# A change to a kernel

A Trainium2 kernel in Tile. Each change is traced through the code before it is run; then its result is given, and at the end why.

## The kernel

This version passes the check below. Parts that the changes do not touch are left out, as marked.

~~~python
from contextlib import ExitStack
import concourse.bass as bass
import concourse.tile as tile
from concourse import mybir
from concourse.masks import make_identity
from concourse._compat import with_exitstack
F32 = mybir.dt.float32
I32 = mybir.dt.int32
AF = mybir.ActivationFunctionType
ALU = mybir.AluOpType
AX = mybir.AxisListType
PSUM = bass.MemoryType.PSUM
DRAM = bass.MemoryType.DRAM
P = 128
NB = 4
NC = 4
NS = 16
CN = NC * NS
CH = 10
KCONV = 4
SL = CH + 1
TW = 20
TM = TW + 1
NE = 8
CAPACITY = int(1.5 * 4 * 512 * 2 / NE)
S_CW, S_CB, S_BDT, S_D, S_NW, S_AL, S_RS = 0, 16, 20, 24, 28, 30, 94
S_ALL = 95
@with_exitstack
def mamba_then_moe(ctx, tc, x, w_in, w_dt, w_bc, w_out, small, w_r, w1, b1, w2, b2, out, capacity=CAPACITY):
    nc = tc.nc
    B, L, DM = x.shape
    KM = DM // P
    G = B // NB
    NTOK = B * L
    NT = NTOK // P
    HF = w1.shape[2]
    NH = HF // P
    NSLOT = NE * capacity
    dram = ctx.enter_context(tc.tile_pool(name="dram", bufs=1, space=DRAM))
    x1_d = dram.tile([NTOK, DM], F32, tag="x1_d", name="x1_d")
    lg_d = dram.tile([NTOK, NE], F32, tag="lg_d", name="lg_d")
    ein_d = dram.tile([NSLOT, DM], F32, tag="ein_d", name="ein_d")
    eo_d = dram.tile([NSLOT, DM], F32, tag="eo_d", name="eo_d")
    const = ctx.enter_context(tc.tile_pool(name="const", bufs=1))
    ident = const.tile([P, P], F32, tag="ident", name="ident")
    make_identity(nc, ident)
    ones = const.tile([P, P], F32, tag="ones", name="ones")
    nc.gpsimd.memset(ones, 1.0)
    tri = const.tile([P, P], F32, tag="tri", name="tri")
# ... lines 50 to 54 left out
    desc = const.tile([P, NE], F32, tag="desc", name="desc")
    for e in range(NE):
        nc.gpsimd.memset(desc[:, e : e + 1], float(NE - e))
    eps_ln = const.tile([P, 1], F32, tag="eps_ln", name="eps_ln")
    nc.gpsimd.memset(eps_ln, 1e-5)
    gates = const.tile([P, 2, NT], F32, tag="gates", name="gates")
    slot_g = const.tile([P, 2, NT], I32, tag="slot_g", name="slot_g")
    carry = const.tile([P, NE], F32, tag="carry", name="carry")
    nc.gpsimd.memset(carry, 0.0)
    ps_mm = ctx.enter_context(tc.tile_pool(name="ps_mm", bufs=2, space=PSUM))
    def routing(g, route, rows):
        N = NT // 2
        t0 = g * N
        lg = route.tile([P, N, NE], F32, tag="lg", name=f"lg_{g}")
# ... lines 69 to 71 left out
        def wide(v):
            return v.unsqueeze(2).to_broadcast([P, N, NE])
        descb = desc.unsqueeze(1).to_broadcast([P, N, NE])
        def small_tile(tag):
            return route.tile([P, N], F32, tag=tag, name=f"{tag}_{g}")
        def big_tile(tag):
            return route.tile([P, N, NE], F32, tag=tag, name=f"{tag}_{g}")
# ... lines 79 to 105 left out
        flat = both.rearrange("p i e -> p (i e)")
        within = ps_mm.tile([P, 512], F32, tag="mm", name=f"within_{g}")
        total = ps_mm.tile([P, 512], F32, tag="mm", name=f"total_{g}")
        nc.tensor.matmul(within[:, : N * NE], tri, flat, start=True, stop=True)
        nc.tensor.matmul(total[:, : N * NE], ones, flat, start=True, stop=True)
        tot = route.tile([P, NE, N], F32, tag="tot", name=f"tot_{g}")
# ... lines 112 to 115 left out
        keep_on = route.tile([P, NE, N], F32, tag="keep_on", name=f"keep_on_{g}")
        nc.vector.memset(keep_on, 1.0)
        nc.vector.memset(keep_on[:, :, 0:1], 0.0)
        incl = route.tile([P, NE, N], F32, tag="incl", name=f"incl_{g}")
# ... lines 120 to 137 left out
        slot_s = route.tile([P, 2, N], I32, tag="slot_s", name=f"slot_s_{g}")
# ... lines 139 to 157 left out
        for i in range(N):
            row = rows.tile([P, DM], F32, tag="row", name=f"row_{g}_{i}")
# ... lines 160 to 169 left out
    with ExitStack() as mctx:
        wpool = mctx.enter_context(tc.tile_pool(name="wpool", bufs=1))
        big = mctx.enter_context(tc.tile_pool(name="big", bufs=1))
        pU = mctx.enter_context(tc.tile_pool(name="pU", bufs=4))
        p1 = mctx.enter_context(tc.tile_pool(name="p1", bufs=1))
        p2 = mctx.enter_context(tc.tile_pool(name="p2", bufs=2))
        dbc = mctx.enter_context(tc.tile_pool(name="dbc", bufs=3, space=DRAM))
        ps_u = mctx.enter_context(tc.tile_pool(name="ps_u", bufs=1, space=PSUM))
        ps_b = mctx.enter_context(tc.tile_pool(name="ps_b", bufs=1, space=PSUM))
        ps_y = mctx.enter_context(tc.tile_pool(name="ps_y", bufs=1, space=PSUM))
        ps_n = mctx.enter_context(tc.tile_pool(name="ps_n", bufs=1, space=PSUM))
        zero = p2.tile([P, DM], F32, tag="v", name="zero")
# ... lines 182 to 190 left out
        sm = wpool.tile([P, S_ALL], F32, tag="sm", name="sm")
        nc.sync.dma_start(out=sm, in_=small)
        w_in_sb = wpool.tile([P, KM, 2 * NC * P], F32, tag="w_in", name="w_in_sb")
        nc.sync.dma_start(out=w_in_sb, in_=w_in.rearrange("(k p) o -> p k o", p=P))
        w_dt_sb = wpool.tile([P, NC, NC * P], F32, tag="w_dt", name="w_dt_sb")
        nc.sync.dma_start(out=w_dt_sb, in_=w_dt.rearrange("(k p) o -> p k o", p=P))
        w_bc_sb = wpool.tile([P, NC, 48], F32, tag="w_bc", name="w_bc_sb")
        nc.sync.dma_start(out=w_bc_sb, in_=w_bc.rearrange("(k p) o -> p k o", p=P))
        w_out_sb = wpool.tile([P, NC, DM], F32, tag="w_out", name="w_out_sb")
        nc.sync.dma_start(out=w_out_sb, in_=w_out.rearrange("(k p) o -> p k o", p=P))
        w_r_sb = wpool.tile([P, KM, NE], F32, tag="w_r", name="w_r_sb")
        nc.sync.dma_start(out=w_r_sb, in_=w_r.rearrange("(k p) o -> p k o", p=P))
        brow = wpool.tile([P, P], F32, tag="brow", name="brow")
# ... lines 204 to 207 left out
        hd = wpool.tile([P, NC], F32, tag="hd", name="hd")
        def column(value, tag):
            t = wpool.tile([P, 1], F32, tag=tag, name=tag)
            nc.gpsimd.memset(t, value)
            return t
# ... lines 213 to 217 left out
        mhalf = wpool.tile([P, NB], F32, tag="mhalf", name="mhalf")
        nc.gpsimd.memset(mhalf, -0.5)
        bound = wpool.tile([P, P], F32, tag="bound", name="bound")
        nc.gpsimd.memset(bound, 1.0 / 400.0)
        a16 = wpool.tile([P, CN], F32, tag="a16", name="a16")
        nc.scalar.activation(a16, sm[:, S_AL : S_AL + CN], AF.Tanh, scale=0.5 / (5.0 + 1e-8))
        nc.scalar.activation(a16, a16, AF.Exp, scale=10.0)
        nc.vector.tensor_scalar(a16, a16, -0.5 / (8.0 + 1e-8), None, ALU.mult)
        scl = wpool.tile([P, 1], F32, tag="scl", name="scl")
# ... lines 227 to 235 left out
        taps = wpool.tile([P, NC * KCONV, P], F32, tag="taps", name="taps")
        for i in range(NC * KCONV):
            nc.vector.tensor_scalar(taps[:, i, :], ident, sm[:, S_CW + i : S_CW + i + 1], None, ALU.mult)
        NDA = 8
        dAs = []
        for i in range(NDA):
            d = big.tile([P, NS * NB, SL], F32, tag=f"dA{i}", name=f"dA{i}")
# ... lines 243 to 245 left out
        for i in range(2):
            t = wpool.tile([48, TW // CH, G, NB, SL], F32, tag=f"cst{i}", name=f"cst{i}")
            nc.vector.memset(t, 1.0)
            cst.append(t)
        windows = [(tb, min(TM, L - tb), min(TW, L - tb)) for tb in range(0, L, TW)]
        NW = len(windows)
        QW = TW // CH * G * NC
        todo = []
        def at(time, what, *args):
            todo.append((time, len(todo), what, args))
        def view(t, n, T):
            return t[:, : n * B * T].rearrange("p (c t b) -> p c t b", c=n, b=B)
        W = [dict() for _ in windows]
        units = {}
        def mm(name):
            return ps_mm.tile([P, 512], F32, tag="mm", name=name)
        hist = (KCONV - 1) * B
        def tiles_of(w):
            S = B * windows[w][1]
            return [(lo, min(P, S - lo)) for lo in range(0, S, P)]
        def load(w):
            tb, T, ny = windows[w]
            W[w]["xt"] = []
            for lo, R in tiles_of(w):
                xt = p2.tile([P, DM], F32, tag="xt", name=f"xt_{w}_{lo}", bufs=3)
                nc.sync.dma_start(
                    out=xt[:R],
                    in_=x[:, tb + lo // B : tb + (lo + R) // B, :].rearrange("b t d -> t b d"),
                )
                W[w]["xt"].append(xt)
        def rms(w, step):
            r = W[w]
            if step == 0:
                r["xn"], r["ss"] = [], []
            for i, (lo, R) in enumerate(tiles_of(w)):
                if step == 0:
                    xn = p2.tile([P, DM], F32, tag="xn", name=f"xn_{w}_{lo}", bufs=2)
                    ss = p2.tile([P, 1], F32, tag="ss", name=f"ss_{w}_{lo}")
                    nc.scalar.activation(xn[:R], r["xt"][i][:R], AF.Square, accum_out=ss[:R])
                    r["xn"].append(xn)
                    r["ss"].append(ss)
                ss, xn = r["ss"][i], r["xn"][i]
                if step == 1:
                    nc.gpsimd.tensor_scalar(ss[:R], ss[:R], 1.0 / DM, 1e-6, ALU.mult, ALU.add)
                    nc.gpsimd.tensor_tensor(ss[:R], ss[:R], mhalf[:R, 0:1], ALU.pow)
                if step == 2:
                    nc.vector.tensor_scalar(xn[:R], r["xt"][i][:R], ss[:R], None, ALU.mult)
        def turn(w):
            r = W[w]
            S = B * windows[w][1]
            r["ptr"] = ptr = mm(f"ptr_{w}")
            for i, (lo, R) in enumerate(tiles_of(w)):
                for k in range(KM):
                    nc.tensor.transpose(
                        ptr[:, k * S + lo : k * S + lo + R],
                        r["xn"][i][:R, k * P : (k + 1) * P], ident[:R, :R],
                    )
        def turned(w):
            r = W[w]
            S = B * windows[w][1]
            r["xnT"] = xnT = p2.tile([P, KM * B * TM], F32, tag="xnT", name=f"xnT_{w}")
            for k in range(KM):
                nc.scalar.activation(
                    xnT[:, k * S : (k + 1) * S], r["ptr"][:, k * S : (k + 1) * S], AF.Copy,
                    scale=sm[:, S_NW + k : S_NW + k + 1],
                )
        def project(w, half):
            r = W[w]
            S = B * windows[w][1]
            r["pp", half] = pp = mm(f"pp_{w}_{half}")
            for i in range(2):
                o = 2 * half + i
# ... lines 318 to 324 left out
        def branch(w, half):
            r = W[w]
            S = B * windows[w][1]
            if half == 0:
                r["xb"] = xb = p1.tile([P, NC, hist + TM * B], F32, tag="xb", name=f"xb_{w}")
                if w == 0:
                    nc.gpsimd.memset(xb[:, :, 0:hist], 0.0)
                else:
                    nc.gpsimd.tensor_copy(xb[:, :, 0:hist], W[w - 1]["xh"])
            nc.scalar.copy(
                r["xb"][:, 2 * half : 2 * half + 2, hist : hist + S],
                r["pp", half][:, : 2 * S].rearrange("p (c x) -> p c x", c=2),
            )
            if half == 1 and w + 1 < NW:
                r["xh"] = p2.tile([P, NC, hist], F32, tag="xh", name=f"xh_{w}")
                nc.gpsimd.tensor_copy(r["xh"], r["xb"][:, :, TW * B : TW * B + hist])
        def gate(w, half):
            r = W[w]
            S = B * windows[w][1]
            if half == 0:
                r["sg"] = p2.tile([P, NC * B * TM], F32, tag="sg", name=f"sg_{w}")
            cut = r["sg"][:, half * 2 * S : (half + 1) * 2 * S]
            pp = r["pp", 2 + half]
            nc.scalar.activation(cut, pp[:, : 2 * S], AF.Tanh, scale=0.5)
            nc.vector.scalar_tensor_tensor(cut, cut, 1.0, pp[:, : 2 * S], ALU.add, ALU.mult)
        def convolve(w, c):
            r = W[w]
            S = B * windows[w][1]
            if c % 2 == 0:
                r["pc"] = mm(f"pc_{w}_{c}")
            out_c = r["pc"][:, c % 2 * S : (c % 2 + 1) * S]
            for k in range(KCONV):
                nc.tensor.matmul(
                    out_c, taps[:, c * KCONV + k, :], r["xb"][:, c, k * B : k * B + S],
                    start=(k == 0), stop=False,
                )
            nc.tensor.matmul(
                out_c, brow, ident[:, c : c + 1].to_broadcast([P, S]), start=False, stop=True
            )
        def convolved(w, half):
            r = W[w]
            S = B * windows[w][1]
            if half == 0:
                r["xc"] = p1.tile([P, NC * B * TM], F32, tag="xc", name=f"xc_{w}")
            cut = r["xc"][:, half * 2 * S : (half + 1) * 2 * S]
            nc.scalar.activation(cut, r["pc"][:, : 2 * S], AF.Tanh, scale=0.5)
            nc.vector.scalar_tensor_tensor(
                cut, cut, 1.0, r["pc"][:, : 2 * S], ALU.add, ALU.mult
            )
        def find_bc(w):
            r = W[w]
            S = B * windows[w][1]
            r["pb"] = pb = mm(f"pb_{w}")
            for k in range(NC):
                nc.tensor.matmul(
                    pb[:48, :S], w_bc_sb[:, k, :], r["xc"][:, k * S : (k + 1) * S],
                    start=(k == 0), stop=(k == NC - 1),
                )
        def spread_bc(w):
            tb, T, ny = windows[w]
            r = W[w]
            S = B * T
            nch = (ny + CH - 1) // CH
            pbv = r["pb"][:48, :S].rearrange("p (t g b) -> p g b t", g=G, b=NB)
            cs = cst[w % 2]
            r["b_d"] = dbc.tile([TW // CH, G, NS, NB, CH], F32, tag="b_d", name=f"b_d_{w}")
            r["c_d"] = dbc.tile([TW // CH, G, NS, NB, SL], F32, tag="c_d", name=f"c_d_{w}")
# ... lines 392 to 407 left out
            if w == 0:
                b0 = p1.tile([NS, B], F32, tag="b0", name="b0")
                nc.scalar.copy(b0, r["pb"][:NS, :B])
                b0_d = dbc.tile([NS, B], F32, tag="b0_d", name="b0_d")
                nc.sync.dma_start(out=b0_d, in_=b0)
                r["b0"] = p1.tile([P, NS, B], F32, tag="b0b", name="b0b")
# ... lines 414 to 417 left out
        def skip_of(w, c):
            r = W[w]
            S = B * windows[w][1]
            if c == 0:
                r["dx"] = p2.tile([P, NC * B * TM], F32, tag="dx", name=f"dx_{w}")
            nc.gpsimd.tensor_scalar(
                r["dx"][:, c * S : (c + 1) * S], r["xc"][:, c * S : (c + 1) * S],
                hd[:, c : c + 1], None, ALU.mult,
            )
        def find_dt(w, c):
            r = W[w]
            S = B * windows[w][1]
            if c % 2 == 0:
                r["pd"] = mm(f"pd_{w}_{c}")
            for k in range(NC):
                nc.tensor.matmul(
                    r["pd"][:, c % 2 * S : (c % 2 + 1) * S],
                    w_dt_sb[:, k, c * P : (c + 1) * P],
                    r["xc"][:, k * S : (k + 1) * S],
                    start=(k == 0), stop=(k == NC - 1),
                )
        def clip_dt(w, half):
            r = W[w]
            S = B * windows[w][1]
            if half == 0:
                r["sp"] = p1.tile([P, NC * B * TM], F32, tag="sp", name=f"sp_{w}")
            for i in range(2):
                c = 2 * half + i
                nc.vector.tensor_scalar(
                    r["sp"][:, c * S : (c + 1) * S], r["pd"][:, i * S : (i + 1) * S],
                    sm[:, S_BDT + c : S_BDT + c + 1], 30.0, ALU.add, ALU.min,
                )
        def softplus(w):
            sp = W[w]["sp"][:, : NC * B * windows[w][1]]
            nc.scalar.activation(sp, sp, AF.Exp)
            nc.scalar.activation(sp, sp, AF.Ln, bias=b_one)
            r = W[w]
            T = windows[w][1]
            r["dt"] = p1.tile([P, NC * B * TM], F32, tag="dt", name=f"dt_{w}")
            nc.scalar.activation(
                by_sequence(r["dt"], T), view(sp, NC, T).rearrange("p c t b -> p c b t"), AF.Tanh,
                scale=k_dt, bias=b_tanh,
            )
        def by_sequence(t, T):
            return t[:, : NC * B * T].rearrange("p (c b t) -> p c b t", c=NC, b=B)
        def finish_dt(w):
            dt = W[w]["dt"][:, : NC * B * windows[w][1]]
            nc.vector.tensor_scalar(dt, dt, 2.0 * r_dt, c_dt, ALU.mult, ALU.add)
        def weigh_x(w):
            r = W[w]
            T = windows[w][1]
            r["dtx"] = p2.tile([P, NC * B * TM], F32, tag="dtx", name=f"dtx_{w}")
            for c in range(NC):
                nc.gpsimd.tensor_tensor(
                    by_sequence(r["dtx"], T)[:, c],
                    by_sequence(r["dt"], T)[:, c],
                    view(r["xc"], NC, T)[:, c].rearrange("p t b -> p b t"),
                    ALU.mult,
                )
        NTH = 5
        n_th = 0
        def tanhs(w, c, n0, n1):
# ... lines 480 to 483 left out
            if n0 == 0:
                r["th", c] = big.tile(
# ... lines 486 to 497 left out
        def first_states():
            r = W[0]
            dtxv = by_sequence(r["dtx"], windows[0][1])
            for g in range(G):
                v = units[g, -1]
                v.U = pU.tile([P, CN, NB, SL], F32, tag="U", name=f"U_{g}_first")
                v.h_last = v.U[:, :, :, CH]
                seqs = slice(g * NB, (g + 1) * NB)
                for c in range(NC):
                    nc.gpsimd.tensor_tensor(
                        v.h_last[:, c * NS : (c + 1) * NS, :],
                        dtxv[:, c, seqs, 0].unsqueeze(1).to_broadcast([P, NS, NB]),
                        r["b0"][:, :, seqs],
                        ALU.mult,
                    )
                v.nm = f"{g}_first"
                for step in range(4):
                    norm(v, step)
        def norm(v, step):
            if step == 0:
                v.sq = p2.tile([P, NB, CN], F32, tag="sq", name=f"sq_{v.nm}", bufs=1)
                nc.gpsimd.tensor_tensor(
                    v.sq.rearrange("p b x -> p x b"), v.h_last, v.h_last, ALU.mult
                )
            elif step == 1:
                v.part = p2.tile([P, NB], F32, tag="part", name=f"part_{v.nm}")
                nc.vector.tensor_reduce(v.part, v.sq, AX.X, ALU.add)
            elif step == 2:
                v.total = mm(f"total_{v.nm}")
                nc.tensor.matmul(v.total[:, :NB], bound, v.part, start=True, stop=True)
            elif step == 3:
                v.f = p2.tile([P, NB], F32, tag="f", name=f"f_{v.nm}")
                nc.vector.tensor_scalar(v.f, v.total[:, :NB], 1e-18, None, ALU.add)
                nc.gpsimd.tensor_tensor(v.f, v.f, mhalf, ALU.pow)
            else:
                v.pn = ps_n.tile([P, NB], F32, tag="pn", name=f"pn_{v.nm}")
                nc.tensor.matmul(v.pn, ident, v.f, start=True, stop=True)
        n_dA = 0
        def expand(v, c):
            nonlocal n_dA
            dA = dAs[n_dA % NDA]
            n_dA += 1
            v.dA[c] = dA
            w, g, su = v.w, v.g, v.su
            if su < CH:
                nc.gpsimd.memset(dA[:, :, 1 + su :], 0.0)
            n = min(TW, windows[w][1] - 1)
            th = W[w]["th", c][:, :, : B * n].rearrange("p n (b t) -> p n b t", b=B)
            nc.scalar.activation(
                dA.rearrange("p (n b) t -> p n b t", b=NB)[:, :, :, 1 : 1 + su],
                th[:, :, g * NB : (g + 1) * NB, v.t0 : v.t0 + su], AF.Exp, scale=16.0,
            )
        def need_b(v):
            v.bb = p2.tile([P, NS * NB * CH], F32, tag="bb", name=f"bb_{v.nm}")
            nc.sync.dma_start(
                out=v.bb,
                in_=W[v.w]["b_d"][v.j, v.g].rearrange("n b t -> (n b t)").partition_broadcast(P),
            )
        def place_b(v):
            pb = ps_b.tile([P, 1024], F32, tag="pbc", name=f"pbc_{v.nm}")
            lo = 512 - NS * NB * CH // 2
            v.pb = pb[:, lo : lo + NS * NB * CH]
            nc.scalar.copy(v.pb, v.bb)
        def scan(v, c):
            if c == 0:
                v.U = pU.tile([P, CN, NB, SL], F32, tag="U", name=f"U_{v.nm}")
                v.h_last = v.U[:, :, :, CH]
            ut = ps_u.tile([P, 1024], F32, tag="u", name=f"u_{v.nm}_{c}")
# ... lines 566 to 590 left out
        def need_c(v):
            v.cb = p2.tile([P, NS * NB * SL], F32, tag="cb", name=f"cb_{v.nm}")
            nc.sync.dma_start(
                out=v.cb,
                in_=W[v.w]["c_d"][v.j, v.g].rearrange("n b t -> (n b t)").partition_broadcast(P),
            )
        def times_c(v, c):
            cut = v.U[:, c * NS : (c + 1) * NS].rearrange("p x b t -> p (x b t)")
            nc.gpsimd.tensor_tensor(cut, cut, v.cb, ALU.mult)
        def sum_rest(v, n0, n1):
            ty = v.ty
            if n0 == 0:
                py = ps_y.tile([P, 512], F32, tag="py", name=f"py_{v.nm}")
                v.py = py[:, : NC * NB * ty].rearrange("p (c b t) -> p c b t", c=NC, b=NB)
            Uc = v.U.rearrange("p (c n) b t -> p c n b t", n=NS)
            for n in range(n0, n1):
                nc.tensor.matmul(
                    v.py, ident, Uc[:, :, n, :, 0:ty], start=(n == 0), stop=False
                )
        def sum_last(v):
            ty = v.ty
            r = W[v.w]
            dxv = view(r["dx"], NC, windows[v.w][1]).rearrange("p c t b -> p c b t")
            dxv = dxv[:, :, v.g * NB : (v.g + 1) * NB, v.t0 : v.t0 + ty]
            nc.tensor.matmul(v.py, ident, dxv, start=False, stop=True)
        def gated(v):
            sgv = view(W[v.w]["sg"], NC, windows[v.w][1])
            sgv = sgv[:, :, v.t0 : v.t0 + v.ty, v.g * NB : (v.g + 1) * NB]
            nc.vector.tensor_tensor(sgv, sgv, v.py.rearrange("p c b t -> p c t b"), ALU.mult)
        def load_again(w, lo, R):
            tb = windows[w][0]
            v = p2.tile([P, DM], F32, tag="v", name=f"v_{w}_{lo}", bufs=2)
            nc.sync.dma_start(
                out=v[:R],
                in_=x[:, tb + lo // B : tb + (lo + R) // B, :].rearrange("b t d -> t b d"),
            )
            W[w]["v", lo] = v
        def leave(w, lo, R, step):
            tb, T, ny = windows[w]
            S = B * T
            r = W[w]
            nm = f"{w}_{lo}"
            v = r["v", lo]
            if step == 0:
                r["po", lo] = po = mm(f"po_{nm}")
                for c in range(NC):
                    nc.tensor.matmul(
                        po[:R, :DM], r["sg"][:, c * S + lo : c * S + lo + R], w_out_sb[:, c, :],
                        start=(c == 0), stop=(c == NC - 1),
                    )
            elif step == 1:
                nc.vector.scalar_tensor_tensor(
                    v[:R], r["po", lo][:R, :DM], scl[:R], v[:R], ALU.mult, ALU.add
                )
                st = p2.tile([P, 6], F32, tag="st", name=f"st_{nm}")
                nc.vector.bn_stats(st[:R], v[:R])
                r["mv", lo] = mv = p2.tile([P, 2], F32, tag="mv", name=f"mv_{nm}")
                nc.vector.bn_aggr(mv[:R], st[:R])
            elif step == 2:
                r["rs", lo] = rs = p2.tile([P, 1], F32, tag="rs", name=f"rs_{nm}")
                nc.gpsimd.tensor_scalar(rs[:R], r["mv", lo][:R, 1:2], 0.25e-5, None, ALU.add)
                nc.gpsimd.tensor_tensor(rs[:R], rs[:R], mhalf[:R, 0:1], ALU.pow)
            elif step == 3:
                nc.vector.tensor_scalar(
                    v[:R], v[:R], r["mv", lo][:R, 0:1], r["rs", lo][:R], ALU.subtract, ALU.mult
                )
                a, b = tb + lo // B, tb + (lo + R) // B
                nc.sync.dma_start(out=x1_d.rearrange("(b t) d -> t b d", b=B)[a:b], in_=v[:R])
            elif step == 4:
                r["pt", lo] = pt = mm(f"pt_{nm}")
                for k in range(KM):
                    nc.tensor.transpose(
                        pt[:, k * R : (k + 1) * R], v[:R, k * P : (k + 1) * P], ident[:R, :R]
                    )
            elif step == 5:
                r["vT", lo] = vT = p2.tile([P, KM * P], F32, tag="vT", name=f"vT_{nm}", bufs=1)
                nc.scalar.copy(vT[:, : KM * R], r["pt", lo][:, : KM * R])
            elif step == 6:
                r["pl", lo] = pl = mm(f"pl_{nm}")
                for k in range(KM):
                    nc.tensor.matmul(
                        pl[:R, :NE], r["vT", lo][:, k * R : (k + 1) * R], w_r_sb[:, k, :],
                        start=(k == 0), stop=(k == KM - 1),
                    )
            else:
                lgt = p2.tile([P, NE], F32, tag="lgt", name=f"lgt_{nm}")
                nc.scalar.copy(lgt[:R], r["pl", lo][:R, :NE])
                a, b = tb + lo // B, tb + (lo + R) // B
                nc.sync.dma_start(out=lg_d.rearrange("(b t) e -> t b e", b=B)[a:b], in_=lgt[:R])
        for w, (tb, T, ny) in enumerate(windows):
            t = w * QW
            nch = (ny + CH - 1) // CH
            at(t - 40, load, w)
            for i, d in enumerate((-31.7, -30.9, -28.6)):
                at(t + d, rms, w, i)
            at(t - 27.4, turn, w)
            at(t - 26.5, turned, w)
            at(t - 26.2, project, w, 0)
            at(t - 25.4, branch, w, 0)
            at(t - 25.2, project, w, 1)
            at(t - 24.4, branch, w, 1)
            for c, d in enumerate((-23.2, -22.2, -21.2, -20.2)):
                at(t + d, convolve, w, c)
            at(t - 21.4, convolved, w, 0)
            at(t - 19.4, convolved, w, 1)
            at(t - 19.2, find_bc, w)
            at(t - 18.4, spread_bc, w)
            for c, d in enumerate((-18.2, -17.2, -16.2, -15.2)):
                at(t + d, find_dt, w, c)
            at(t - 16.4, clip_dt, w, 0)
            at(t - 14.4, clip_dt, w, 1)
            for c in range(NC):
                at(t - 8.5 + 0.9 * c, skip_of, w, c)
# ... lines 704 to 710 left out
            for c in range(NC):
                for i in range(0, NS, 2):
                    at(t + starts[c] + (ends[c] - starts[c]) * i / NS, tanhs, w, c, i, i + 2)
            at(t + 1.2, project, w, 2)
            at(t + 2.0, gate, w, 0)
            at(t + 3.2, project, w, 3)
            at(t + 4.0, gate, w, 1)
            for i, (lo, R) in enumerate(
                (lo, min(P, B * ny - lo)) for lo in range(0, B * ny, P)
            ):
                at(t + 18, load_again, w, lo, R)
                for step, d in enumerate((24.4, 25.2, 25.6, 26.5, 27.2, 27.6, 28.4, 28.8)):
                    at(t + d + 1.2 * i, leave, w, lo, R, step)
            for j in range(nch):
                for g in range(G):
                    v = Unit()
                    v.w, v.j, v.g, v.nm = w, j, g, f"{g}_{w}_{j}"
                    v.t0 = j * CH
                    v.ty, v.su = min(CH, ny - v.t0), min(CH, T - 1 - v.t0)
                    v.dA = {}
                    last = tb + v.t0 + v.ty == L
                    n = w * (TW // CH) + j
                    units[g, n] = v
                    q = t + NC * (G * j + g)
                    def start(v=v, n=n):
                        v.before = units[v.g, n - 1]
                    at(q - 5.0, need_b, v)
                    at(q - 0.35, place_b, v)
# ... lines 739 to 744 left out
                    if not last:
                        for step, d in enumerate((4.1, 4.7, 4.9, 5.6, 7.3)):
                            at(q + d, norm, v, step)
                    for i in range(4):
                        at(q + 8.3 + i, sum_rest, v, i * NS // 4, (i + 1) * NS // 4)
                    at(q + 11.4, sum_last, v)
                    at(q + 11.7, gated, v)
        with tc.manual_schedule():
            for g in range(G):
                units[g, -1] = Unit()
                at(NC * g - 0.7, norm, units[g, -1], 4)
            todo.sort(key=lambda e: (e[0], e[1]))
            for _, _, what, args in todo:
                what(*args)
    with ExitStack() as rctx:
        route = rctx.enter_context(tc.tile_pool(name="route", bufs=2))
        rows = rctx.enter_context(tc.tile_pool(name="rows", bufs=4))
        for g in range(2):
            routing(g, route, rows)
    blk = next(n for n in (512, 384, 256, 128) if capacity % n == 0)
    NSB = blk // P
    with ExitStack() as ectx:
        wp = ectx.enter_context(tc.tile_pool(name="ew", bufs=2))
        hp = ectx.enter_context(tc.tile_pool(name="eh", bufs=2))
        ps_e = ectx.enter_context(tc.tile_pool(name="ps_e", bufs=4, space=PSUM))
        b1s = hp.tile([P, NE * NH], F32, tag="b1s", name="b1s", bufs=1)
        nc.sync.dma_start(out=b1s, in_=b1)
        for e in range(NE):
            w1s = wp.tile([P, KM, HF], F32, tag="w1s", name=f"w1s_{e}")
            nc.sync.dma_start(out=w1s, in_=w1[e].rearrange("(k p) h -> p k h", p=P))
            w2s = wp.tile([P, NH, DM], F32, tag="w2s", name=f"w2s_{e}")
            nc.scalar.dma_start(out=w2s, in_=w2[e].rearrange("(k p) o -> p k o", p=P))
            b2s = wp.tile([P, DM], F32, tag="b2s", name=f"b2s_{e}")
            nc.sync.dma_start(out=b2s, in_=b2[e].partition_broadcast(P))
            for t in range(capacity // blk):
                nm = f"{e}_{t}"
                at = e * capacity + t * blk
                xe = hp.tile([P, NSB, DM], F32, tag="xe", name=f"xe_{nm}", bufs=3)
# ... lines 783 to 785 left out
                xeT = hp.tile([P, KM, blk], F32, tag="xeT", name=f"xeT_{nm}")
                for k in range(KM):
                    pt = ps_mm.tile([P, 512], F32, tag="mm", name=f"ept_{nm}_{k}")
# ... lines 789 to 793 left out
                hT = hp.tile([P, NH, blk], F32, tag="hT", name=f"hT_{nm}")
                for c in range(NH):
                    ph = ps_e.tile([P, 512], F32, tag="ph", name=f"ph_{nm}_{c}")
# ... lines 797 to 806 left out
                oe = hp.tile([P, NSB, DM], F32, tag="oe", name=f"oe_{nm}")
                for s in range(NSB):
                    po = ps_mm.tile([P, 512], F32, tag="mm", name=f"epo_{nm}_{s}")
# ... lines 810 to 818 left out
    with tc.tile_pool(name="comb", bufs=4) as cp:
        for i in range(NT):
            row = cp.tile([P, DM], F32, tag="row1", name=f"row1_{i}")
            nc.sync.dma_start(out=row, in_=x1_d[i * P : (i + 1) * P, :])
            for k in range(2):
                got = cp.tile([P, DM], F32, tag=f"got{k}", name=f"got{k}_{i}")
# ... lines 825 to 835 left out
            st = cp.tile([P, 6], F32, tag="st2", name=f"st2_{i}")
            nc.vector.bn_stats(st, row)
            mv = cp.tile([P, 2], F32, tag="mv2", name=f"mv2_{i}")
            nc.vector.bn_aggr(mv, st)
            rs = cp.tile([P, 1], F32, tag="rs2", name=f"rs2_{i}")
# ... lines 841 to 846 left out
    def chunks(v, n):
        v = np.asarray(v)
        return v.reshape(n, P, -1).transpose(1, 0, 2).reshape(P, -1)
# ... lines 850 to 853 left out
    rs = np.broadcast_to(np.asarray(i["L0_attn_residual_scale"]).reshape(1, 1), (P, 1))
# ... lines 855 to 880 left out
def build(arrays, capacity=CAPACITY):
    import concourse.bacc as bacc
    nc = bacc.Bacc("TRN2", target_bir_lowering=False, num_devices=1)
    args = [
        nc.dram_tensor(f"in_{k}", a.shape, mybir.dt.from_np(a.dtype), kind="ExternalInput").ap()
        for k, a in arrays.items()
    ]
    B, L, DM = arrays["x"].shape
    out = nc.dram_tensor("out_y", (B * L, DM), F32, kind="ExternalOutput").ap()
    with tile.TileContext(nc) as tc:
        mamba_then_moe(tc, *args, out, capacity=capacity)
    return nc
def kernel(**inputs):
    import numpy as np
    from concourse.bass_utils import run_bass_kernel_spmd
    arrays = {k: np.ascontiguousarray(v) for k, v in laid_out(inputs).items()}
    nc = build(arrays)
    r = run_bass_kernel_spmd(nc, [{f"in_{k}": a for k, a in arrays.items()}], core_ids=[0])
    return r.results[0]["out_y"].reshape(arrays["x"].shape)
~~~

## The check

Each version is built for the chip and then run in the instruction-level simulator with its race detector on. The run must end, and the outputs must be finite and agree with the reference within bounds. A version can fail by a data race, a semaphore race, a deadlock, NaN or inf, wrong values, a read of memory that it has not written, or a refusal by the build. The simulator fills memory that was never written with NaN and refuses most reads of bytes that still belong to an earlier tile. Tile gives a tile its slot at its first write; tiles of one tag take their slots in the order in which the code first writes them, while other ready work may be reordered; a deadlock over slots is found when the kernel is built.

## Change 1, to the kernel above

~~~diff
--- before.py
+++ after.py
@@ -260,45 +260,59 @@
         def mm(name):
             return ps_mm.tile([P, 512], F32, tag="mm", name=name)
         hist = (KCONV - 1) * B
-        def tiles_of(w):
-            S = B * windows[w][1]
-            return [(lo, min(P, S - lo)) for lo in range(0, S, P)]
+        HR = B * TM // 2
         def load(w):
             tb, T, ny = windows[w]
-            W[w]["xt"] = []
-            for lo, R in tiles_of(w):
-                xt = p2.tile([P, DM], F32, tag="xt", name=f"xt_{w}_{lo}", bufs=3)
-                nc.sync.dma_start(
-                    out=xt[:R],
-                    in_=x[:, tb + lo // B : tb + (lo + R) // B, :].rearrange("b t d -> t b d"),
-                )
-                W[w]["xt"].append(xt)
+            R = B * T // 2
+            W[w]["xt"] = xt = p2.tile([HR, 2, DM], F32, tag="xt", name=f"xt_{w}")
+            xw = x[:, tb : tb + T, :].rearrange("b t d -> t b d")
+            for i in range(2):
+                fetch(xt, xw, R, i)
+        def fetch(rows, steps, R, i):
+            done = 0
+            while done < R:
+                step, b = divmod(i * R + done, B)
+                n = R - done if b == 0 and (R - done) % B == 0 else min(B - b, R - done)
+                if b == 0 and n >= B:
+                    n -= n % B
+                    nc.sync.dma_start(
+                        out=rows[done : done + n, i, :], in_=steps[step : step + n // B]
+                    )
+                else:
+                    nc.sync.dma_start(
+                        out=rows[done : done + n, i, :], in_=steps[step, b : b + n]
+                    )
+                done += n
         def rms(w, step):
             r = W[w]
+            R = B * windows[w][1] // 2
             if step == 0:
-                r["xn"], r["ss"] = [], []
-            for i, (lo, R) in enumerate(tiles_of(w)):
+                r["xn"] = p2.tile([HR, 2, DM], F32, tag="xn", name=f"xn_{w}", bufs=1)
+                r["ss"] = p2.tile([P, 2], F32, tag="ss", name=f"ss_{w}")
+            ss, xn, xt = r["ss"], r["xn"], r["xt"]
+            if step == 1:
+                nc.gpsimd.tensor_scalar(ss[:R], ss[:R], 1.0 / DM, 1e-6, ALU.mult, ALU.add)
+                nc.gpsimd.tensor_tensor(ss[:R], ss[:R], mhalf[:R, 0:2], ALU.pow)
+                return
+            for i in range(2):
                 if step == 0:
-                    xn = p2.tile([P, DM], F32, tag="xn", name=f"xn_{w}_{lo}", bufs=2)
-                    ss = p2.tile([P, 1], F32, tag="ss", name=f"ss_{w}_{lo}")
-                    nc.scalar.activation(xn[:R], r["xt"][i][:R], AF.Square, accum_out=ss[:R])
-                    r["xn"].append(xn)
-                    r["ss"].append(ss)
-                ss, xn = r["ss"][i], r["xn"][i]
-                if step == 1:
-                    nc.gpsimd.tensor_scalar(ss[:R], ss[:R], 1.0 / DM, 1e-6, ALU.mult, ALU.add)
-                    nc.gpsimd.tensor_tensor(ss[:R], ss[:R], mhalf[:R, 0:1], ALU.pow)
-                if step == 2:
-                    nc.vector.tensor_scalar(xn[:R], r["xt"][i][:R], ss[:R], None, ALU.mult)
+                    nc.scalar.activation(
+                        xn[:R, i], xt[:R, i], AF.Square, accum_out=ss[:R, i : i + 1]
+                    )
+                else:
+                    nc.scalar.activation(
+                        xn[:R, i], xt[:R, i], AF.Copy, scale=ss[:R, i : i + 1]
+                    )
         def turn(w):
             r = W[w]
             S = B * windows[w][1]
+            R = S // 2
             r["ptr"] = ptr = mm(f"ptr_{w}")
-            for i, (lo, R) in enumerate(tiles_of(w)):
+            for i in range(2):
                 for k in range(KM):
                     nc.tensor.transpose(
-                        ptr[:, k * S + lo : k * S + lo + R],
-                        r["xn"][i][:R, k * P : (k + 1) * P], ident[:R, :R],
+                        ptr[:, k * S + i * R : k * S + (i + 1) * R],
+                        r["xn"][:R, i, k * P : (k + 1) * P], ident[:R, :R],
                     )
         def turned(w):
             r = W[w]
@@ -338,21 +352,23 @@
             if half == 1 and w + 1 < NW:
                 r["xh"] = p2.tile([P, NC, hist], F32, tag="xh", name=f"xh_{w}")
                 nc.gpsimd.tensor_copy(r["xh"], r["xb"][:, :, TW * B : TW * B + hist])
-        def gate(w, half):
-            r = W[w]
-            S = B * windows[w][1]
-            if half == 0:
+        def gate(w, half, step):
+            r = W[w]
+            S = B * windows[w][1]
+            if half == 0 and step == 0:
                 r["sg"] = p2.tile([P, NC * B * TM], F32, tag="sg", name=f"sg_{w}")
             cut = r["sg"][:, half * 2 * S : (half + 1) * 2 * S]
             pp = r["pp", 2 + half]
-            nc.scalar.activation(cut, pp[:, : 2 * S], AF.Tanh, scale=0.5)
-            nc.vector.scalar_tensor_tensor(cut, cut, 1.0, pp[:, : 2 * S], ALU.add, ALU.mult)
+            if step == 0:
+                nc.scalar.activation(cut, pp[:, : 2 * S], AF.Tanh, scale=0.5)
+            else:
+                nc.vector.scalar_tensor_tensor(cut, cut, 1.0, pp[:, : 2 * S], ALU.add, ALU.mult)
         def convolve(w, c):
             r = W[w]
             S = B * windows[w][1]
             if c % 2 == 0:
-                r["pc"] = mm(f"pc_{w}_{c}")
-            out_c = r["pc"][:, c % 2 * S : (c % 2 + 1) * S]
+                r["pc", c // 2] = mm(f"pc_{w}_{c}")
+            out_c = r["pc", c // 2][:, c % 2 * S : (c % 2 + 1) * S]
             for k in range(KCONV):
                 nc.tensor.matmul(
                     out_c, taps[:, c * KCONV + k, :], r["xb"][:, c, k * B : k * B + S],
@@ -361,16 +377,17 @@
             nc.tensor.matmul(
                 out_c, brow, ident[:, c : c + 1].to_broadcast([P, S]), start=False, stop=True
             )
-        def convolved(w, half):
-            r = W[w]
-            S = B * windows[w][1]
-            if half == 0:
+        def convolved(w, half, step):
+            r = W[w]
+            S = B * windows[w][1]
+            if half == 0 and step == 0:
                 r["xc"] = p1.tile([P, NC * B * TM], F32, tag="xc", name=f"xc_{w}")
             cut = r["xc"][:, half * 2 * S : (half + 1) * 2 * S]
-            nc.scalar.activation(cut, r["pc"][:, : 2 * S], AF.Tanh, scale=0.5)
-            nc.vector.scalar_tensor_tensor(
-                cut, cut, 1.0, r["pc"][:, : 2 * S], ALU.add, ALU.mult
-            )
+            pc = r["pc", half]
+            if step == 0:
+                nc.scalar.activation(cut, pc[:, : 2 * S], AF.Tanh, scale=0.5)
+            else:
+                nc.vector.scalar_tensor_tensor(cut, cut, 1.0, pc[:, : 2 * S], ALU.add, ALU.mult)
         def find_bc(w):
             r = W[w]
             S = B * windows[w][1]
@@ -510,9 +527,10 @@
                         r["b0"][:, :, seqs],
                         ALU.mult,
                     )
-                v.nm = f"{g}_first"
+                v.nm, v.slot = f"{g}_first", 2 * NB * g
                 for step in range(4):
                     norm(v, step)
+        norms = ps_n.tile([P, 512], F32, tag="norms", name="norms")
         def norm(v, step):
             if step == 0:
                 v.sq = p2.tile([P, NB, CN], F32, tag="sq", name=f"sq_{v.nm}", bufs=1)
@@ -523,14 +541,14 @@
                 v.part = p2.tile([P, NB], F32, tag="part", name=f"part_{v.nm}")
                 nc.vector.tensor_reduce(v.part, v.sq, AX.X, ALU.add)
             elif step == 2:
-                v.total = mm(f"total_{v.nm}")
-                nc.tensor.matmul(v.total[:, :NB], bound, v.part, start=True, stop=True)
+                v.total = norms[:, v.slot : v.slot + NB]
+                nc.tensor.matmul(v.total, bound, v.part, start=True, stop=True)
             elif step == 3:
                 v.f = p2.tile([P, NB], F32, tag="f", name=f"f_{v.nm}")
-                nc.vector.tensor_scalar(v.f, v.total[:, :NB], 1e-18, None, ALU.add)
+                nc.vector.tensor_scalar(v.f, v.total, 1e-18, None, ALU.add)
                 nc.gpsimd.tensor_tensor(v.f, v.f, mhalf, ALU.pow)
             else:
-                v.pn = ps_n.tile([P, NB], F32, tag="pn", name=f"pn_{v.nm}")
+                v.pn = norms[:, v.slot + NB : v.slot + 2 * NB]
                 nc.tensor.matmul(v.pn, ident, v.f, start=True, stop=True)
         n_dA = 0
         def expand(v, c):
@@ -617,71 +635,92 @@
             sgv = view(W[v.w]["sg"], NC, windows[v.w][1])
             sgv = sgv[:, :, v.t0 : v.t0 + v.ty, v.g * NB : (v.g + 1) * NB]
             nc.vector.tensor_tensor(sgv, sgv, v.py.rearrange("p c b t -> p c t b"), ALU.mult)
-        def load_again(w, lo, R):
-            tb = windows[w][0]
-            v = p2.tile([P, DM], F32, tag="v", name=f"v_{w}_{lo}", bufs=2)
-            nc.sync.dma_start(
-                out=v[:R],
-                in_=x[:, tb + lo // B : tb + (lo + R) // B, :].rearrange("b t d -> t b d"),
-            )
-            W[w]["v", lo] = v
-        def leave(w, lo, R, step):
+        def load_again(w):
+            tb, T, ny = windows[w]
+            W[w]["v"] = v = p2.tile([HR, 2, DM], F32, tag="v", name=f"v_{w}")
+            xw = x[:, tb : tb + ny, :].rearrange("b t d -> t b d")
+            for i in range(2):
+                fetch(v, xw, B * ny // 2, i)
+        def leave(w, step):
             tb, T, ny = windows[w]
             S = B * T
             r = W[w]
-            nm = f"{w}_{lo}"
-            v = r["v", lo]
+            R = B * ny // 2
+            v = r["v"]
             if step == 0:
-                r["po", lo] = po = mm(f"po_{nm}")
-                for c in range(NC):
-                    nc.tensor.matmul(
-                        po[:R, :DM], r["sg"][:, c * S + lo : c * S + lo + R], w_out_sb[:, c, :],
-                        start=(c == 0), stop=(c == NC - 1),
-                    )
+                r["po"] = po = mm(f"po_{w}")
+                for i in range(2):
+                    for c in range(NC):
+                        nc.tensor.matmul(
+                            po[:R, i * DM : (i + 1) * DM],
+                            r["sg"][:, c * S + i * R : c * S + (i + 1) * R], w_out_sb[:, c, :],
+                            start=(c == 0), stop=(c == NC - 1),
+                        )
             elif step == 1:
+                flat = v[:R].rearrange("p i d -> p (i d)")
                 nc.vector.scalar_tensor_tensor(
-                    v[:R], r["po", lo][:R, :DM], scl[:R], v[:R], ALU.mult, ALU.add
-                )
-                st = p2.tile([P, 6], F32, tag="st", name=f"st_{nm}")
-                nc.vector.bn_stats(st[:R], v[:R])
-                r["mv", lo] = mv = p2.tile([P, 2], F32, tag="mv", name=f"mv_{nm}")
-                nc.vector.bn_aggr(mv[:R], st[:R])
+                    flat, r["po"][:R, : 2 * DM], scl[:R], flat, ALU.mult, ALU.add
+                )
+                st = p2.tile([P, 2, 6], F32, tag="st", name=f"st_{w}")
+                r["mv"] = mv = p2.tile([P, 2, 2], F32, tag="mv", name=f"mv_{w}")
+                for i in range(2):
+                    nc.vector.bn_stats(st[:R, i], v[:R, i])
+                for i in range(2):
+                    nc.vector.bn_aggr(mv[:R, i], st[:R, i])
             elif step == 2:
-                r["rs", lo] = rs = p2.tile([P, 1], F32, tag="rs", name=f"rs_{nm}")
-                nc.gpsimd.tensor_scalar(rs[:R], r["mv", lo][:R, 1:2], 0.25e-5, None, ALU.add)
-                nc.gpsimd.tensor_tensor(rs[:R], rs[:R], mhalf[:R, 0:1], ALU.pow)
+                r["rs"] = rs = p2.tile([P, 2], F32, tag="rs", name=f"rs_{w}")
+                r["mr"] = mr = p2.tile([P, 2], F32, tag="mr", name=f"mr_{w}")
+                mv = r["mv"]
+                nc.gpsimd.tensor_scalar(rs[:R], mv[:R, :, 1], 0.25e-5, None, ALU.add)
+                nc.gpsimd.tensor_tensor(rs[:R], rs[:R], mhalf[:R, 0:2], ALU.pow)
+                nc.gpsimd.tensor_tensor(mr[:R], rs[:R], mv[:R, :, 0], ALU.mult)
+                nc.gpsimd.tensor_scalar(mr[:R], mr[:R], -1.0, None, ALU.mult)
             elif step == 3:
-                nc.vector.tensor_scalar(
-                    v[:R], v[:R], r["mv", lo][:R, 0:1], r["rs", lo][:R], ALU.subtract, ALU.mult
-                )
-                a, b = tb + lo // B, tb + (lo + R) // B
-                nc.sync.dma_start(out=x1_d.rearrange("(b t) d -> t b d", b=B)[a:b], in_=v[:R])
+                for i in range(2):
+                    nc.scalar.activation(
+                        v[:R, i], v[:R, i], AF.Identity,
+                        scale=r["rs"][:R, i : i + 1], bias=r["mr"][:R, i : i + 1],
+                    )
+                n = ny // 2
+                for i in range(2):
+                    nc.sync.dma_start(
+                        out=x1_d.rearrange("(b t) d -> t b d", b=B)[tb + i * n : tb + (i + 1) * n],
+                        in_=v[:R, i],
+                    )
             elif step == 4:
-                r["pt", lo] = pt = mm(f"pt_{nm}")
-                for k in range(KM):
-                    nc.tensor.transpose(
-                        pt[:, k * R : (k + 1) * R], v[:R, k * P : (k + 1) * P], ident[:R, :R]
-                    )
+                r["pt"] = pt = mm(f"pt_{w}")
+                for i in range(2):
+                    for k in range(KM):
+                        nc.tensor.transpose(
+                            pt[:, (i * KM + k) * R : (i * KM + k + 1) * R],
+                            v[:R, i, k * P : (k + 1) * P], ident[:R, :R],
+                        )
             elif step == 5:
-                r["vT", lo] = vT = p2.tile([P, KM * P], F32, tag="vT", name=f"vT_{nm}", bufs=1)
-                nc.scalar.copy(vT[:, : KM * R], r["pt", lo][:, : KM * R])
+                r["vT"] = vT = p2.tile([P, 2 * KM * HR], F32, tag="vT", name=f"vT_{w}", bufs=1)
+                nc.scalar.copy(vT[:, : 2 * KM * R], r["pt"][:, : 2 * KM * R])
             elif step == 6:
-                r["pl", lo] = pl = mm(f"pl_{nm}")
-                for k in range(KM):
-                    nc.tensor.matmul(
-                        pl[:R, :NE], r["vT", lo][:, k * R : (k + 1) * R], w_r_sb[:, k, :],
-                        start=(k == 0), stop=(k == KM - 1),
-                    )
+                r["pl"] = pl = mm(f"pl_{w}")
+                for i in range(2):
+                    for k in range(KM):
+                        nc.tensor.matmul(
+                            pl[:R, i * NE : (i + 1) * NE],
+                            r["vT"][:, (i * KM + k) * R : (i * KM + k + 1) * R], w_r_sb[:, k, :],
+                            start=(k == 0), stop=(k == KM - 1),
+                        )
             else:
-                lgt = p2.tile([P, NE], F32, tag="lgt", name=f"lgt_{nm}")
-                nc.scalar.copy(lgt[:R], r["pl", lo][:R, :NE])
-                a, b = tb + lo // B, tb + (lo + R) // B
-                nc.sync.dma_start(out=lg_d.rearrange("(b t) e -> t b e", b=B)[a:b], in_=lgt[:R])
+                lgt = p2.tile([P, 2, NE], F32, tag="lgt", name=f"lgt_{w}")
+                nc.scalar.copy(lgt[:R].rearrange("p i e -> p (i e)"), r["pl"][:R, : 2 * NE])
+                n = ny // 2
+                for i in range(2):
+                    nc.sync.dma_start(
+                        out=lg_d.rearrange("(b t) e -> t b e", b=B)[tb + i * n : tb + (i + 1) * n],
+                        in_=lgt[:R, i],
+                    )
         for w, (tb, T, ny) in enumerate(windows):
             t = w * QW
             nch = (ny + CH - 1) // CH
             at(t - 40, load, w)
-            for i, d in enumerate((-31.7, -30.9, -28.6)):
+            for i, d in enumerate((-31.7, -30.9, -28.2)):
                 at(t + d, rms, w, i)
             at(t - 27.4, turn, w)
             at(t - 26.5, turned, w)
@@ -691,13 +730,15 @@
             at(t - 24.4, branch, w, 1)
             for c, d in enumerate((-23.2, -22.2, -21.2, -20.2)):
                 at(t + d, convolve, w, c)
-            at(t - 21.4, convolved, w, 0)
-            at(t - 19.4, convolved, w, 1)
-            at(t - 19.2, find_bc, w)
-            at(t - 18.4, spread_bc, w)
-            for c, d in enumerate((-18.2, -17.2, -16.2, -15.2)):
+            at(t - 21.5, convolved, w, 0, 0)
+            at(t - 20.9, convolved, w, 0, 1)
+            at(t - 19.5, convolved, w, 1, 0)
+            at(t - 18.9, convolved, w, 1, 1)
+            at(t - 18.8, find_bc, w)
+            at(t - 17.8, spread_bc, w)
+            for c, d in enumerate((-17.8, -16.8, -15.8, -14.9)):
                 at(t + d, find_dt, w, c)
-            at(t - 16.4, clip_dt, w, 0)
+            at(t - 15.9, clip_dt, w, 0)
             at(t - 14.4, clip_dt, w, 1)
             for c in range(NC):
                 at(t - 8.5 + 0.9 * c, skip_of, w, c)
@@ -711,16 +752,15 @@
             for c in range(NC):
                 for i in range(0, NS, 2):
                     at(t + starts[c] + (ends[c] - starts[c]) * i / NS, tanhs, w, c, i, i + 2)
-            at(t + 1.2, project, w, 2)
-            at(t + 2.0, gate, w, 0)
-            at(t + 3.2, project, w, 3)
-            at(t + 4.0, gate, w, 1)
-            for i, (lo, R) in enumerate(
-                (lo, min(P, B * ny - lo)) for lo in range(0, B * ny, P)
-            ):
-                at(t + 18, load_again, w, lo, R)
-                for step, d in enumerate((24.4, 25.2, 25.6, 26.5, 27.2, 27.6, 28.4, 28.8)):
-                    at(t + d + 1.2 * i, leave, w, lo, R, step)
+            at(t + 2.4, project, w, 2)
+            at(t + 3.5, gate, w, 0, 0)
+            at(t + 4.1, gate, w, 0, 1)
+            at(t + 3.6, project, w, 3)
+            at(t + 4.5, gate, w, 1, 0)
+            at(t + 5.1, gate, w, 1, 1)
+            at(t + 18, load_again, w)
+            for step, d in enumerate((24.4, 25.9, 26.3, 27.3, 28.2, 28.8, 29.6, 30.2)):
+                at(t + d, leave, w, step)
             for j in range(nch):
                 for g in range(G):
                     v = Unit()
@@ -730,6 +770,7 @@
                     v.dA = {}
                     last = tb + v.t0 + v.ty == L
                     n = w * (TW // CH) + j
+                    v.slot = 2 * NB * (G * ((n + 1) % 2) + g)
                     units[g, n] = v
                     q = t + NC * (G * j + g)
                     def start(v=v, n=n):
@@ -743,16 +784,16 @@
                         at(q + c, scan, v, c)
                         at(q + c + 4.2, times_c, v, c)
                     if not last:
-                        for step, d in enumerate((4.1, 4.7, 4.9, 5.6, 7.3)):
+                        for step, d in enumerate((4.1, 4.7, 4.95, 5.7, 7.5)):
                             at(q + d, norm, v, step)
                     for i in range(4):
-                        at(q + 8.3 + i, sum_rest, v, i * NS // 4, (i + 1) * NS // 4)
-                    at(q + 11.4, sum_last, v)
-                    at(q + 11.7, gated, v)
+                        at(q + 8.6 + i, sum_rest, v, i * NS // 4, (i + 1) * NS // 4)
+                    at(q + 11.75, sum_last, v)
+                    at(q + 12.2, gated, v)
         with tc.manual_schedule():
             for g in range(G):
                 units[g, -1] = Unit()
-                at(NC * g - 0.7, norm, units[g, -1], 4)
+                at(NC * g - 0.5, norm, units[g, -1], 4)
             todo.sort(key=lambda e: (e[0], e[1]))
             for _, _, what, args in todo:
                 what(*args)
~~~

### Trace

1. Hunks in order.
 - `load`/`fetch`/`rms`/`turn`: `xt` and `xn` become `[HR, 2, DM]`, with `xt` bufs 3 to 2, `xn` bufs 2 to 1 and `ss` `[P, 2]`. The normalising multiply moves from vector to scalar.
 - `gate`, `convolved`: split into two steps, and `pc` is keyed by half.
 - `norm`: `total` and `pn` become columns of one `norms` bank from `ps_n`, by `v.slot`.
 - `load_again`/`leave`: both halves in one tile `v`, one `po`, `pt`, `pl` each (tag "mm"), with a new `mr`.
 - Times: many of the calls are shifted.

2. Sizes. `S_NW` spans 28 to 30, so KM = 2 and DM = 256. `2 * S` must fit 512 columns, the old code cut windows into pieces of 128, and the capacity formula suggests 2048 tokens. That fits B = 8, so G = 2, QW = 16, HR = 84. This is inferred. All windows but the last have T = 21, ny = 20; the last has T = ny.

3. `fetch` by hand, R = 84. For i = 0, at done = 0, `84 % 8` is 4, so n = 8 and one step is copied; this repeats to done = 80. Then n = 4, taking `steps[10, 0:4]`. For i = 1, the first row is 84, `divmod` gives step 10, b = 4, n = 4; then step 11, b = 0, with 80 rows left, n = 80, `steps[11:21]`. All 84 rows of both halves are written once. For the last window each half is one copy. `load_again` uses R = 80 (less at the end), always aligned. No unwritten row is read, since the consumers use `[:R]` with the same R.

4. Order of tokens. `ptr` columns `k*S + i*R` with 84 rows restore step*B+b order. In `leave`, `sg` columns `c*S + i*80` stop at 160 of 168, and row i*80 is step i*10, which matches `tb + i * n` with n = 10. The layout agrees.

5. Arithmetic. `mr` is -(rs*mean), so `Identity` with scale rs and bias mr gives (v-mean)*rs, as before. `Copy` with a column scale already stands in `turned`. `mhalf[:R, 0:2]` lies inside its NB = 4 columns. `flat` combines one PSUM input with SBUF ones. Pool touches only SBUF in the new lines: `ss`, `mhalf`, `mv`, `rs`, `mr`. Operands are legal.

6. PSUM groups sharing a bank. `po` uses 512 columns, exactly a bank; half 0 finishes its four matmuls before half 1's `start=True`. The Trainium skill's PSUM page says the first matmul flag clears bits, not data, so half 0 stays. `pl` is alike, `pt` needs 320 columns, and each `norms` group is a single matmul.

7. `norms` slots. `v.slot = 2 * NB * (G * ((n + 1) % 2) + g)` gives 0, 8, 16, 24. For n = -1 the formula gives 8g, equal to `2 * NB * g`. Unit n writes `pn` at q+7.5; its reader, the next unit's scan, runs at about q+8 to q+11 (scan is partly left out). The slot is rewritten by unit n+2, at q+20.95 at the earliest. Vector reads next to PE writes of other columns could collide, but all columns belong to one tile, and Tile orders same-bank accesses of two engines within a tensor. Values and order hold.

8. Could three "mm" tiles with two slots lock up? Spans modulo 16: pd1 0.2-1.6, pp2 2.4-4.1, pp3 3.6-5.1, ptr 4.6-5.5, pp0 5.8-6.6, pp1 6.8-7.6, po 8.4-9.9, pc0 8.8-11.1, pc1 10.8-13.1, pt 12.2-12.8, pb 13.2-14.2, pl 13.6-14.2, pd0 14.2-16.1. Never more than two overlap, bar the tie at 14.2: `spread_bc` and `find_dt(w,0)` share the same float time, and `spread_bc` was appended first, so pb is read first.

9. Other tags. `xt` -40 to -28.2, third tile at -8. `xn` -31.7 to -27.4, next at -15.7. `xnT` last read at t+3.6, third tile at t+5.5. `xc` next first write -5.5, last printed reader `skip_of` at -5.8; `weigh_x`'s time is left out. `py` 8.6 to 12.2, next 12.6. The last `gated` of a window is t+12+12.2 = t+24.2, before `leave` step 0 at 24.4. `vT` 28.8 to 29.6.

10. `dx` does not fit so neatly. `skip_of(w+2, 0)` comes at t+32-8.5 = t+23.5, and bufs = 2, so it needs the slot of `dx(w)`. The last reader, `sum_last` of unit j=1, g=1, now stands at t+12+11.75 = t+23.75; before it was 23.4. The first write now precedes the last read in the code's order. Is there a cycle? Pool blocks at 23.5 for PE's `sum_last`. On PE, before that, come the `norm` step 4 of the unit at q = t+16 (t+23.5, reading `v.f` from Pool at 21.7) and `sum_rest` at 23.6 (from `times_c`, at most 19.2). Nothing printed there needs Pool work after 23.5, so PE reaches `sum_last` and frees the slot.

11. Does the build accept such an inversion? The earlier, passing version had one: `total` first written at 8.9 while po (8.4-9.2) and pc0 (8.8-10.6) held both slots. A forward release alone is therefore not fatal; a cycle is needed, and step 10 finds none.

12. SBUF space, bytes per partition. const about 2656; wpool about 32736 (`w_in` 8192, `w_dt` 8192, `taps` 8192, `w_out` 4096, rest 4064); `dA` 22528; `th` 51200 if it is [P, 16, 160] with 5 buffers (partly left out); `pU` 45056; p1 11680; p2 43584 (`xt` 4096, `xn` 2048, `v` 4096, `vT` 1344, `sg`/`dx`/`dtx` 16128, `bb` 5120, `cb` 5632, `xnT` 2688, `sq` 1024, small ones 1408). The sum is 209440, against about 212992 by the skill's SBUF page (224 KiB less 16). It fits by about 3,400, with unseen tiles able to eat into that. PSUM stays at 2+2+2+1+1 = 8 banks.

13. Split steps. `convolved(w,0,0)` at -21.5 follows `convolve` c=1 at -22.2; (1,0) at -19.5 follows c=3 at -20.2; `find_bc` at -18.8 follows -18.9. `clip_dt` 0 at -15.9 follows c=1 at -16.8. `gate` (1,0) at 4.5 follows `project` 3 at 3.6. Each tile is assigned before use.

14. Weighing. No certain fault appears. The riskiest new access is the `dx` slot reuse, closed by `sum_last` depending only on Pool work before t+23.5; next is the narrow SBUF margin. The forecast is a pass.

Verdict before the run: it passes the check (chance of passing: 79 in 100).

### Result

The version passed the check. It also gave the right result on a Trainium2 chip.

## Why change 1 passed

A near version deadlocked:

~~~text
DeadlockException: Deadlock detected!
Tile total_1_1_0_1237 (needed by I-1238, InstMatmult from kernel.py::544) is waiting for a slot of tag 'mm' of pool 'ps_mm' (bufs=2); all of that tag's slots are held by pc_3_0_1231, po_0_1210.
If the tiles on a line above must be live at the same time, raise bufs= for their tag or give some of them another tag.
  line 936, in kernel: nc = build(arrays)
  line 929, in build: with tile.TileContext(nc) as tc:
~~~

From that version to this one:

~~~diff
--- before.py
+++ after.py
@@ -528,7 +528,8 @@
                         ALU.mult,
                     )
-                v.nm = f"{g}_first"
+                v.nm, v.slot = f"{g}_first", 2 * NB * g
                 for step in range(4):
                     norm(v, step)
+        norms = ps_n.tile([P, 512], F32, tag="norms", name="norms")
         def norm(v, step):
             if step == 0:
@@ -541,12 +542,12 @@
                 nc.vector.tensor_reduce(v.part, v.sq, AX.X, ALU.add)
             elif step == 2:
-                v.total = mm(f"total_{v.nm}")
-                nc.tensor.matmul(v.total[:, :NB], bound, v.part, start=True, stop=True)
+                v.total = norms[:, v.slot : v.slot + NB]
+                nc.tensor.matmul(v.total, bound, v.part, start=True, stop=True)
             elif step == 3:
                 v.f = p2.tile([P, NB], F32, tag="f", name=f"f_{v.nm}")
-                nc.vector.tensor_scalar(v.f, v.total[:, :NB], 1e-18, None, ALU.add)
+                nc.vector.tensor_scalar(v.f, v.total, 1e-18, None, ALU.add)
                 nc.gpsimd.tensor_tensor(v.f, v.f, mhalf, ALU.pow)
             else:
-                v.pn = ps_n.tile([P, NB], F32, tag="pn", name=f"pn_{v.nm}")
+                v.pn = norms[:, v.slot + NB : v.slot + 2 * NB]
                 nc.tensor.matmul(v.pn, ident, v.f, start=True, stop=True)
         n_dA = 0
@@ -770,4 +771,5 @@
                     last = tb + v.t0 + v.ty == L
                     n = w * (TW // CH) + j
+                    v.slot = 2 * NB * (G * ((n + 1) % 2) + g)
                     units[g, n] = v
                     q = t + NC * (G * j + g)
~~~

The tag "mm" has two slots, and the change stretches their holders. `po` now collects both halves and is read at `leave` step 1, so it lives from 24.4 to 25.9. `pc` of half 0 is taken at `convolve` c=0 and freed only by the second `convolved` step. Modulo the 16 time units of a window (inferred, G = 2), these are 8.4 to 9.9 and 8.8 to 11.1, and a unit's `norm` step 2 falls at 4 + 4.95 = 8.95, inside both.

In the near version that step ran `v.total = mm(f"total_{v.nm}")`. The build found `total_1_1_0` waiting for a slot of 'mm' while `pc_3_0` and `po_0` held both. Those are exactly the three tiles of that moment. The message does not say what closes the cycle. By the printed times, if each engine keeps code order, `pc_3_0` needs `convolve` c=1 (9.8), queued behind the waiting matmul, and `po_0` needs vector's `leave` step 1 (9.9), queued behind `norm` step 3 (9.7), which reads `v.total`.

Here `v.total = norms[:, v.slot : v.slot + NB]` takes no slot: `norms` is one tile in `ps_n`, which replaces the `pn` tile there. The deciding rule, from the message, is that tiles that must be live together need a slot each. Columns stay separate because `v.slot` alternates with `(n + 1) % 2` and g, and `total` and `pn` are NB apart.

The trace in hindsight. The forecast was right. Steps 7 and 8 decide it: `norms` leaves "mm" and its columns do not clash, and no third "mm" tile is needed at once.

Step 11 holds: "A forward release alone is therefore not fatal". Its premise, that the earlier version had `total` at 8.9 with both slots held, recounts correctly (`po` 8.4 to 9.2, `pc` 8.8 to 10.6), and that version passed; but the near version's same triple, with `po` held to 9.9 and `pc` to 11.1, deadlocked. By the printed times `leave` step 1, which frees `po`, stood before `norm` step 3 on vector (9.2 against 9.6) and now stands behind it (9.9 against 9.7), which makes the cycle that the step says is needed.

Step 10 rested on scheduling it could not fully see; the pass settles its `dx` doubt. Steps 2, 9 and 12 used inferred sizes or left-out lines.

To carry over. When a change lengthens the life of tiles that share a tag, list every tile of that tag live at each moment in code order and compare the count with `bufs`, including short ones such as `total`; where it is larger, look for a cycle.
